# A change to a kernel

A Trainium2 kernel in raw Bass. Each change is traced through the code before it is run; then its result is given, and at the end why.

## The inputs

From the reference program:

~~~python
kernel_name = 'mk_gnn_resnorm_d4_gnn_r8_50d453'
~~~

The reference program's inputs, by name, type and shape:

~~~text
x: float32 [6250, 128]
src: int32 [206250]
dst: int32 [206250]
edge_attr_128: float32 [206250, 128]
edge_type_8: int32 [206250]
L0_gnn_W_emb: float32 [128, 128]
L0_gnn_b_emb: float32 [128]
L0_gnn_bases: float32 [2, 4, 128, 128]
L0_gnn_w_coe: float32 [2, 8, 4]
L0_gnn_self_loop: float32 [2, 128, 128]
L0_gnn_bn_gamma: float32 [2, 128]
L0_gnn_bn_beta: float32 [2, 128]
L0_gnn_bn_mean: float32 [2, 128]
L0_gnn_bn_var: float32 [2, 128]
L2_gnn_W_msg: float32 [128, 128]
L2_gnn_attn_w: float32 [256]
L2_gnn_W_res: float32 [128, 128]
L2_gnn_passthrough_coef: float32 [1]
~~~

## The kernel

This version passes the check below. Parts that the changes do not touch are left out, as marked.

~~~python
from contextlib import ExitStack
import concourse.bass as bass
from concourse import mybir
ALU = mybir.AluOpType
ACT = mybir.ActivationFunctionType
AX = mybir.AxisListType
F32 = mybir.dt.float32
F16 = mybir.dt.float16
BF16 = mybir.dt.bfloat16
I32 = mybir.dt.int32
P = 128
D = 128
NODES, EDGES = 6250, 206250
RELATIONS, BASES, LAYERS = 8, 4, 2
# ... lines 15 to 23 left out
REAL_CHUNKS = -(-EDGES // CHUNK)
PAD_DST = 8192
GROUPS, PER = 7, 5
SLOTS = GROUPS * PER
TILE_STEP = SLOTS * P // CHUNK
WIN = 8
# ... lines 30 to 33 left out
QUARTERS, QW, QCOLS = 4, 32, 10
# ... lines 35 to 39 left out
CELLS = NT + 2
OWN, LEFT = NT, NT + 1
BANK = 512 // QW
BLOCKS = [(b * BANK, min(BANK, NT - b * BANK)) for b in range(-(-NT // BANK))]
BATCH = 4
BATCHES = [range(b, min(b + BATCH, CELLS)) for b in range(0, CELLS, BATCH)]
LASTB = len(BATCHES) - 1
SPIECE = 10
SPIECES = (NT + 1) // SPIECE
REC = 5
TW = RELATIONS * D
GW = 2 * D + RELATIONS
# ... lines 52 to 64 left out
assert (NT + 1) % SPIECE == 0 and LEFT in BATCHES[LASTB] and OWN in BATCHES[LASTB]
# ... lines 66 to 95 left out
def build(nc, ins, out):
# ... lines 97 to 106 left out
    k.table_d = [dram(f"table_{l}", (NPAD * RELATIONS, D)) for l in range(LAYERS)]
# ... lines 108 to 113 left out
    with ExitStack() as ctx:
# ... lines 115 to 117 left out
        both = sb("state_and_spare", [P, 2 * NPAD + NT])
# ... lines 119 to 132 left out
        with ExitStack() as layers:
            inner = lambda name, shape, dt=F32: layers.enter_context(nc.sbuf_tensor(name, shape, dt))
            k.rank8 = inner("rank8", [P, RELATIONS])
            k.iota8 = inner("iota8", [P, RELATIONS])
# ... lines 137 to 139 left out
            k.wr = inner("relation_weights", [P, LAYERS, TW])
# ... lines 141 to 143 left out
            k.norm = inner("norm", [P, NT])
# ... lines 145 to 147 left out
            with ExitStack() as sorted_:
# ... lines 149 to 151 left out
                k.count16 = narrow("count16", [P, NT * QW], F16)
# ... lines 153 to 176 left out
def phase_prepare(nc, k):
    with ExitStack() as ctx:
# ... lines 179 to 206 left out
        tri = sb("earlier", [P, P])
# ... lines 208 to 213 left out
        coe = sb("coe", [P, LAYERS * RELATIONS * BASES])
# ... lines 215 to 264 left out
        def _(e):
# ... lines 266 to 269 left out
            e.iota(lob[:, :], [[QW * QPG, QGROUPS]], base=0, channel_multiplier=QW,
                   allow_small_or_imprecise_dtypes=True).then_inc(consts, 1)
            e.iota(hib[:, :], [[QW * QPG, QGROUPS]], base=QW - 1, channel_multiplier=QW,
# ... lines 273 to 281 left out
            e.iota(k.iota8[:, :], [[1, RELATIONS]], base=0, channel_multiplier=0,
                   allow_small_or_imprecise_dtypes=True).then_inc(consts, 1)
            e.iota(k.rank8[:, :], [[1, RELATIONS]], base=1, channel_multiplier=0,
# ... lines 285 to 290 left out
            e.iota(k.count16[:, :], [[1, NT * QW]], base=0, channel_multiplier=0,
# ... lines 292 to 294 left out
            e.iota(k.tile32[:, :], [[QW, NT]], base=0, channel_multiplier=0,
# ... lines 296 to 303 left out
        def _(e):
            for t, ap in ((wemb[:, :], a["L0_gnn_W_emb"]),
# ... lines 306 to 309 left out
                          *((bn[i][:, :, :], a["L0_gnn_bn_" + n].rearrange("l f -> (l f)").partition_broadcast(P)
                             .rearrange("p (l f) -> p l f", l=LAYERS))
                            for i, n in enumerate(("gamma", "beta", "mean", "var")))):
# ... lines 313 to 316 left out
            with e.Fori(0, NSEG) as tb:
# ... lines 318 to 320 left out
                for i in range(SEG):
# ... lines 322 to 325 left out
                    e.activation(tsb[:, slot, :], pt[:, bass.ds(t & 1, 1), :].rearrange("p a c -> p (a c)"), ACT.Copy)
                    e.activation(k.self_[:, bass.ds(t, 1), :], pse[:, bass.ds(t & 1, 1), 0:D], ACT.Copy)
                    e.drain().then_inc(t_bank, 1)
                    e.wait_ge(t_bank, t + 3)
                    e.dma_start(k.table_d[0][bass.ds(t * (P * RELATIONS), P * RELATIONS), :]
                                .rearrange("(p r) f -> p (r f)", r=RELATIONS), tsb[:, slot, :]).then_inc(t_out[slot], 16)
# ... lines 332 to 334 left out
        def _(e):
# ... lines 336 to 338 left out
            with e.Fori(0, NSEG) as tb:
# ... lines 340 to 346 left out
                for i in range(SEG):
                    t = tb * SEG + i
                    e.wait_ge(t_bank, t + 1)
                    for h in range(2):
                        e.matmul(pt[:, bass.ds(t & 1, 1), h * 512:(h + 1) * 512], ht[:, i * P:(i + 1) * P],
                                 k.wr[:, 0, h * 512:(h + 1) * 512], start=True, stop=True)
# ... lines 353 to 355 left out
        def _(e):
            e.wait_ge(weights_in, 9 * 16)
            for b in range(BASES):
                for l in range(LAYERS):
                    for r in range(RELATIONS):
                        w = k.wr[:, l, r * D:(r + 1) * D]
                        c = coe[:, (l * RELATIONS + r) * BASES + b:(l * RELATIONS + r) * BASES + b + 1]
# ... lines 363 to 372 left out
            for m, op in enumerate((ALU.min, ALU.max)):
# ... lines 374 to 445 left out
def phase_first(nc, k):
    with ExitStack() as ctx:
        sb = lambda name, shape, dt=F32: ctx.enter_context(nc.sbuf_tensor(f"f_{name}", shape, dt))
        pb = lambda name, shape, dt=F32: ctx.enter_context(nc.psum_tensor(f"f_{name}", shape, dt))
# ... lines 450 to 453 left out
        rows = sb("rows", [P, SLOTS, GW])
        hot = sb("hot", [P, SLOTS, P])
        near = sb("near", [P, SLOTS])
        agg = sb("agg", [P, GW])
        small = sb("small", [P, 4, RELATIONS])
# ... lines 459 to 470 left out
        earlier = sb("earlier_hits", [P, QUADS, NT], F16)
        put_row = sb("put_row", [P, QUADS, 3, QW], F16)
# ... lines 473 to 475 left out
        shot = spare16[:, at:at + 2 * BANK * P].rearrange("p (s j c) -> p s j c", s=2, c=P)
# ... lines 477 to 485 left out
        dhot = sb("dhot", [P, NT, QW], F16)
        xhot = sb("xhot", [P, 2, NT * QW], F16)
# ... lines 488 to 492 left out
        acc = pb("acc", [P, 512])
        pm = pb("pm", [P, 512])
        count_up = cells(pb("count_up", [P, 512])[:, :], False)
        eighths = count_up.rearrange("p (j e) -> p j e", e=RELATIONS)[:, :, 0]
        sort = pb("sort", [P, 512])
        kk = pm[:, :].bitcast(F16)[:, 0:3 * P].rearrange("p (x c) -> p x c", x=3)
        cnt = pb("cnt", [P, QUARTERS, 512])
# ... lines 500 to 513 left out
        def _(e):
            with e.Fori(0, NT) as t:
# ... lines 516 to 522 left out
                for g in range(GROUPS):
# ... lines 524 to 529 left out
                    e.dma_start(rows[:, s, D:2 * D],
# ... lines 531 to 533 left out
        def _(e):
            with e.Fori(0, NT) as t:
                for g in range(GROUPS):
# ... lines 537 to 539 left out
                    for j in range(g * PER, (g + 1) * PER):
                        e.indirect_dma_start(
                            out=rows[:, j, 0:D], out_offset=None, in_=k.table_d[0],
# ... lines 543 to 545 left out
        def _(e):
# ... lines 547 to 571 left out
            def place(t):
                e.wait_ge(puts_made, t + 1)
                e.wait_ge(t_sb, t)
                for u in range(QUARTERS):
                    for c in range(QCOLS):
                        a = u * QCOLS + c
                        m = e.matmul(pm[0:CELLS + 1, u * 3 * QW:(u + 1) * 3 * QW], put_col[:, a, :],
                                     put_row[:, a, :, :].rearrange("p x r -> p (x r)"), start=c == 0, stop=c == QCOLS - 1)
                m.then_inc(placed, 1)
            def count(t, b):
                lo, n = BLOCKS[b]
                e.wait_ge(shot_made, t * (len(BLOCKS) + 1) + (b + 2))
                e.wait_ge(cnt_moved, (t * len(BLOCKS) + b) * QUARTERS)
                for i in range(2):
                    for u in range(QUARTERS):
                        q = slice(u * QW, (u + 1) * QW)
                        e.matmul(cnt[:, u, 0:n * QW], shotx[q, i, :], xhot[q, i, lo * QW:(lo + n) * QW],
                                 start=i == 0, stop=False)
                for j in range(n):
                    for u in range(QUARTERS):
                        q = slice(u * QW, (u + 1) * QW)
                        m = e.matmul(cnt[:, u, j * QW:(j + 1) * QW], shot[q, b % 2, j, :], dhot[q, lo + j, :],
# ... lines 594 to 607 left out
            def tile(t, first):
                for g in range(GROUPS):
# ... lines 610 to 614 left out
                    for j in range(g * PER, (g + 1) * PER):
                        m = e.matmul(acc[:, 0:GW], hot[:, j, :], rows[:, j, :], start=j == 0, stop=j == SLOTS - 1)
# ... lines 617 to 649 left out
        def _(e):
# ... lines 651 to 653 left out
            with e.Fori(0, NT) as t:
                e.wait_ge(placed, t + 1)
                e.wait_ge(srow_out, t * 16)
                e.activation(key_t[0:CELLS + 1, :, :].rearrange("c x (u r) -> c u x r", r=QW),
                             pm[0:CELLS + 1, 0:QUARTERS * 3 * QW].rearrange("c (u x r) -> c u x r", u=QUARTERS, x=3),
                             ACT.Copy).then_inc(key_moved, 1)
# ... lines 660 to 667 left out
                e.activation(ht[:, :], pm[:, 0:P], ACT.Copy).then_inc(ht_sb, 1)
                e.wait_ge(t_ps, t + 1)
                e.activation(k.self_[:, bass.ds(t, 1), :], pm[:, P:2 * P], ACT.Copy).then_inc(t_sb, 1)
                e.wait_ge(acc_free, t + 1)
                e.dma_start(k.attr_d[:, bass.ds(t * P, P)], agg[:, D:2 * D]).then_inc(attr_out, 16)
                e.wait_ge(stored, t * 16)
                for b, (lo, n) in enumerate(BLOCKS):
                    e.wait_ge(counted, t * len(BLOCKS) + (b + 3))
                    for u in range(QUARTERS):
                        e.activation(mine[:, lo:lo + n, u * QW:(u + 1) * QW],
                                     cnt[:, u, 0:n * QW].rearrange("p (j d) -> p j d", d=QW), ACT.Copy).then_inc(cnt_moved, 1)
# ... lines 679 to 685 left out
        def _(e):
            quads = lambda ap: ap.rearrange("p (u c) -> p u c", c=QCOLS)
            def hits(t):
# ... lines 689 to 695 left out
                e.scalar_tensor_tensor(target[:, :], wrec[:, :, 3], float(QW), dl[:, :], ALU.mult, ALU.add)
                e.drain()
                e.scalar_tensor_tensor(inw[:, :], dl[:, :], float(QW), inw[:, :], ALU.is_lt, ALU.mult)
# ... lines 699 to 711 left out
            def find_left(t):
# ... lines 713 to 716 left out
                e.tensor_scalar(over[:, :], rank[:, :], float(QW), None, ALU.is_ge)
                e.scalar_tensor_tensor(second[:, :], rank[:, :], 2.0 * QW, own[:, :], ALU.is_lt, ALU.mult)
                e.drain()
                e.tensor_tensor(second[:, :], second[:, :], over[:, :], ALU.mult)
                e.tensor_scalar(jump[:, :], jk[:, :], -1.0, 8.0 * OWN, ALU.mult, ALU.add)
# ... lines 722 to 726 left out
            def columns(t):
                e.wait_ge(placed, t)
                e.scalar_tensor_tensor(slot_row[:, :], second[:, :], -float(QW), rank[:, :], ALU.mult, ALU.add)
# ... lines 730 to 737 left out
            def rows_of_slots(t):
# ... lines 739 to 747 left out
                e.tensor_tensor(put_row[:, :, 0, :], repeat(count_up[:, 0:QW], QUADS), spread(slot_row[:, :], QW), ALU.is_equal)
                e.drain()
                e.tensor_tensor(put_row[:, :, 1, :], put_row[:, :, 0, :], spread(source[:, :], QW), ALU.mult)
                e.tensor_tensor(put_row[:, :, 2, :], put_row[:, :, 0, :], spread(target[:, :], QW), ALU.mult)
                e.drain().then_inc(puts_made, 1)
            def take(t):
                e.wait_ge(ring, t * GROUPS + 2 * GROUPS)
                e.wait_ge(attr_out, t * 16)
                e.tensor_copy(agg[:, :], acc[:, 0:GW])
                e.drain().then_inc(acc_free, 1)
            def close(t):
                norm = k.norm[:, bass.ds(t, 1)]
                count = agg[:, 2 * D:]
# ... lines 761 to 771 left out
                e.reduce_sum(norm, small[:, 2, :], AX.X)
                e.drain()
                e.wait_ge(ht_ps, t)
                e.scalar_tensor_tensor(h[:, :], agg[:, 0:D], norm, k.self_[:, bass.ds(t, 1), :].rearrange("p a f -> p (a f)"),
# ... lines 776 to 785 left out
            def keys(t):
                e.wait_ge(key_out, (t + 1) * 2)
                e.tensor_copy(kdi[:, :], key[:, 2, 0:CELLS])
                e.scalar_tensor_tensor(lrow[:, :], key[:, 0, CELLS:], float(P), key[:, 1, LEFT:LEFT + 1], ALU.mult, ALU.add)
                e.drain()
                e.tensor_scalar(kdi[:, :], kdi[:, :], QW - 1, None, ALU.bitwise_and)
# ... lines 792 to 796 left out
                e.tensor_tensor(extra[:, 0:1], kd[:, OWN:OWN + 1], k.tile32[:, bass.ds(t, 1)], ALU.add)
                e.scalar_tensor_tensor(extra[:, 1:2], key[:, 0, CELLS:], float(QW), kd[:, LEFT:LEFT + 1], ALU.mult, ALU.add)
                e.drain()
                e.wait_ge(counted, t * len(BLOCKS) + 2)
                e.tensor_tensor(dhot[:, :, :], repeat(count_up[:, 0:QW], NT), spread(kd[:, 0:NT], QW), ALU.is_equal)
                for i in range(2):
                    e.tensor_scalar(xhot[:, i, :], k.count16[:, :], extra[:, i:i + 1], None, ALU.is_equal)
                e.tensor_tensor(shotx[:, :, :], repeat(count_up[:, 0:P], 2), spread(key[:, 1, OWN:LEFT + 1], P), ALU.is_equal)\
                 .then_inc(shot_made, 1)
            def sources(t, b):
                if b < len(BLOCKS):
                    lo, n = BLOCKS[b]
                    e.wait_ge(counted, t * len(BLOCKS) + (b + 1))
                    e.tensor_tensor(shot[:, b % 2, 0:n, :], repeat(count_up[:, 0:P], n), spread(key[:, 1, lo:lo + n], P),
# ... lines 811 to 813 left out
            e.memset(key_t[:, :, :], 0.0).then_inc(blank, 1)
            e.wait_ge(ring, GROUPS)
            def tile(t, first):
                if not first:
                    take(t - 1)
                hits(t)
                base = k.tbase[:, bass.ds(t, 1)]
                for g in range(GROUPS):
                    e.wait_ge(rec_in[g], (t + 1) * 16)
                    e.wait_ge(ring, t * GROUPS + (g + 1))
                    s = slice(g * PER, (g + 1) * PER)
                    e.tensor_scalar(near[:, s], recs[:, s, 0], base, None, ALU.add)
                    e.drain()
                    e.tensor_tensor(hot[:, s, :], repeat(count_up[:, 0:P], PER), spread(near[:, s], P), ALU.is_equal)
                    e.tensor_tensor(rows[:, s, 2 * D:], repeat(k.iota8[:, :], PER),
                                    spread(recs[:, s, 3], RELATIONS), ALU.is_equal).then_inc(hot_made, 1)
                    if g == 0 and not first:
                        close(t - 1)
                    if 1 <= g <= QUARTERS:
                        hits_before(t, g - 1)
                    if not first:
                        if g == 1:
                            keys(t - 1)
                        if 1 <= g <= len(BLOCKS):
                            sources(t - 1, g - 1)
                    if g == QUARTERS:
                        find_left(t)
                    if g == QUARTERS + 1:
                        columns(t)
                rows_of_slots(t)
            tile(0, True)
            with e.Fori(1, NT) as t:
                tile(t, False)
            take(NT - 1)
            close(NT - 1)
            keys(NT - 1)
            for b in range(len(BLOCKS)):
                sources(NT - 1, b)
            e.drain()
            e.reduce_max(last[:, 0:1], most_left[:, :], AX.X)
            e.reduce_max(last[:, 1:2], peak[:, :], AX.X)
            e.drain().then_inc(last_made, 1)
            e.wait_ge(last_ps, 1)
            e.tensor_copy(lastr[:, :, :].rearrange("a i p -> a (i p)"), sort[0:1, 0:2 * P])
            e.drain()
            e.reduce_max(lastv[:, 0:1], lastr[:, 0, :], AX.X)
            e.reduce_max(lastv[:, 1:2], lastr[:, 1, :], AX.X)
            e.tensor_copy(lastv[:, 2:3], k.most[:, :])
            e.drain()
            e.tensor_scalar(lastv[:, 0:1], lastv[:, 0:1], float(QW), 2.0 * NARROW_SPAN, ALU.is_ge, ALU.mult)
            e.tensor_scalar(lastv[:, 1:2], lastv[:, 1:2], 1.0 / PEAK, TINY / PEAK, ALU.mult, ALU.max)
            e.drain()
            e.tensor_tensor(lastv[:, 2:3], lastv[:, 2:3], lastv[:, 0:1], ALU.max)
            e.drain().then_inc(scale_made, 1)
            e.tensor_copy(k.most[:, :], lastv[:, 2:3])
            e.wait_ge(scale_ps, 1)
            e.tensor_copy(k.scale[:, 1:2], pm[:, 0:1])
            e.drain()
            e.reciprocal(k.scale[:, 0:1], k.scale[:, 1:2])
def phase_second(nc, k):
    with ExitStack() as ctx:
        sb = lambda name, shape, dt=F32: ctx.enter_context(nc.sbuf_tensor(f"g_{name}", shape, dt))
        pb = lambda name, shape, dt=F32: ctx.enter_context(nc.psum_tensor(f"g_{name}", shape, dt))
        def sem(name):
            k.sems.append(nc.alloc_semaphore(name="g_" + name))
            return k.sems[-1]
        hl = sb("hl", [P, NT, 2 * D], F16)
        rest = sb("rest", [P, SEG, D])
        srow = sb("srow", [P, SPIECES, SPIECE * P], F16)
        shot = sb("shot", [P, SPIECES, SPIECE * P], F16)
        OSLOTS, GSLOTS = 5, 3
        ohot = sb("ohot", [P, OSLOTS, BATCH, RELATIONS * QW], F16)
        grow = sb("grow", [P, GSLOTS, BATCH, 2 * D], F16)
        oslot = lambda b: OSLOTS - 1 if b == LASTB else b % (OSLOTS - 1)
        gslot = lambda b: GSLOTS - 1 if b == LASTB else b % (GSLOTS - 1)
        zsb = sb("zsb", [P, RELATIONS, P])
        lcur = sb("lcur", [P, 1], I32)
        h = sb("h", [P, D])
        pen = sb("pen", [P, NSEG, SW], BF16)
        spare16 = k.spare.rearrange("p t f -> p (t f)").bitcast(F16)
# ... lines 894 to 902 stand in the diff
        stored = [sem(f"stored{g}") for g in range(NSEG)]
        s_made, g_ps, g_sb, o_made, scattered = sem("s_made"), sem("g_ps"), sem("g_sb"), sem("o_made"), sem("scattered")
        z_sb, agg_ps, agg_free = sem("z_sb"), sem("agg_ps"), sem("agg_free")
        idx_made, left_in = sem("idx_made"), sem("left_in")
# ... lines 907 to 912 stand in the diff
        LAST_TURN = NSEG - 1
        PIECE_AT = {0: 0, 1: 1, 4: 2, 6: 3, 9: 4}
        MOVE_AT = (3, 5, 7, 9, 11, 12)
        block = ctx.enter_context(nc.Block())
        def wait_moved(e, t, g):
            if g in BY_ACT:
                e.wait_ge(cd_act, t * len(BY_ACT) + (BY_ACT.index(g) + 1))
            else:
                e.wait_ge(cd_dve, t * len(BY_DVE) + (BY_DVE.index(g) + 1))
        @block.sync
        def _(e):
            def run():
                e.dma_start(k.x[:, :, :], k.ins["x"].rearrange("(t p) f -> p t f", p=P)).then_inc(x_in, 16)
                def piece(t, i):
                    e.dma_start(srow[:, i, :], k.srow_d[bass.ds(t, 1), i * SPIECE:(i + 1) * SPIECE, :]
                                .rearrange("a c p -> (a c p)").partition_broadcast(P)).then_inc(srow_in[i], 16)
                def counts(t, g):
                    e.dma_start(csr[:, g, :], k.cs_d[False][bass.ds(t, 1), :, g * SW:(g + 1) * SW]
                                .rearrange("a p c -> (a p) c")).then_inc(cs_in[g], 16)
                def store(t, g):
                    wait_moved(e, t, g)
                    e.dma_start(k.cd_d[False][bass.ds(t, 1), :, g * SW:(g + 1) * SW].rearrange("a p c -> (a p) c"),
                                cdr[:, g, :]).then_inc(stored[g], 16)
                    e.wait_ge(pen_made, t * NSEG + (g + 1))
                    e.dma_start(k.pen_d[bass.ds(t, 1), :, g * SW:(g + 1) * SW].rearrange("a p c -> (a p) c"),
                                pen[:, g, :]).then_inc(stored[g], 16)
                for i in range(SPIECES):
                    piece(0, i)
                e.wait_ge(hl_made, NSEG)
                e.dma_start(k.hl_d.rearrange("(t p) f -> p t f", p=P), hl[:, :, :]).then_inc(hl_out, 16)
                for g in range(NSEG):
                    counts(0, g)
                def tile(t, final):
                    for g in range(NSEG):
                        if not final and g < SPIECES:
                            e.wait_ge(s_made, t * SPIECES + (g + 1))
                            piece(t + 1, g)
                        if not final:
                            e.wait_ge(turned, t * NSEG + (g + 1))
                            counts(t + 1, g)
                        store(t, g)
                with e.Fori(0, NT - 1) as t:
                    tile(t, False)
                tile(NT - 1, True)
                for g in range(NSEG):
                    e.wait_ge(stored[g], NT * 32)
                e.wait_ge(hl_out, 16)
            only(e, k, False, run)
        @block.gpsimd
        def _(e):
            def run():
                e.wait_ge(hl_out, 16)
                with e.Fori(0, NT) as t:
                    e.wait_ge(idx_made, t + 1)
                    e.wait_ge(scattered, t * NB)
                    e.sem_inc(turn, 1)
                    e.indirect_dma_start(
                        out=grow[:, gslot(LASTB), LEFT - BATCHES[LASTB][0], :], out_offset=None, in_=k.hl_d,
                        in_offset=bass.IndirectOffsetOnAxis(ap=lcur[:, 0:1], axis=0)).then_inc(left_in, 16)
            only(e, k, False, run)
        @block.tensor
# ... lines 974 to 990 stand in the diff
                    if b == 0:
                        e.wait_ge(z_sb, t)
                    for i, c in enumerate(BATCHES[b]):
                        for q in range(2):
                            for u in range(QUARTERS):
                                s = slice(u * QW, (u + 1) * QW)
                                m = e.matmul(zps[:, u, 0:RELATIONS * QW], grow[s, gslot(b), i, q * D:(q + 1) * D],
                                             ohot[s, oslot(b), i, :], start=c == 0 and q == 0, stop=c == LEFT and q == 1)
                    m.then_inc(scattered, 1)
                def turn_counts(t, g):
                    e.wait_ge(cs_in[g], (t + 1) * 16)
                    if g:
                        wait_moved(e, t, g - 1)
                    else:
                        e.wait_ge(cd_dve, t * len(BY_DVE))
                    for i in range(SEG):
                        m = e.transpose(tps[:, i * P:(i + 1) * P], csr[:, g, i * P:(i + 1) * P], k.ident16[:, :])
                    m.then_inc(turned, 1)
                def transform(t):
# ... lines 1010 to 1016 stand in the diff
                    for b in range(1, NB):
                        gather(t, b)
                        scatter(t, b - 1)
                        if b in TURN_AT:
                            turn_counts(t, TURN_AT[b])
                    scatter(t, LASTB)
                    if not final:
                        gather(t + 1, 0)
                    turn_counts(t, LAST_TURN)
                    transform(t)
                e.wait_ge(hl_made, NSEG)
                gather(0, 0)
                with e.Fori(0, NT - 1) as t:
                    tile(t, False)
                tile(NT - 1, True)
            only(e, k, False, run)
        @block.scalar
        def _(e):
# ... lines 1035 to 1045 stand in the diff
                            e.wait_ge(stored[g], t * 32)
                            e.activation(cdr[:, g, :], tps, ACT.Copy).then_inc(cd_act, 1)
                    e.wait_ge(scattered, (t + 1) * NB)
                    e.wait_ge(agg_ps, t)
                    e.activation(zsb[:, :, :].rearrange("p r (u d) -> p u r d", d=QW),
                                 zps[:, :, 0:RELATIONS * QW].rearrange("p u (r d) -> p u r d", d=QW), ACT.Copy).then_inc(z_sb, 1)
                roots(e, k, 1)
            only(e, k, False, run)
        @block.vector
        def _(e):
            def run():
                def split(tb):
                    x = k.spare[:, bass.ts(tb, SEG), :]
                    part = [hl[:, bass.ts(tb, SEG), i * D:(i + 1) * D] for i in range(2)]
                    e.tensor_scalar(part[0], x, k.scale[:, 0:1], None, ALU.mult)
                    e.drain()
                    e.scalar_tensor_tensor(rest[:, :, :], x, k.scale[:, 0:1], part[0], ALU.mult, ALU.subtract)
                    e.drain()
                    e.tensor_copy(part[1], rest[:, :, :])
                    e.drain().then_inc(hl_made, 1)
                def piece(t, i, first):
# ... lines 1067 to 1073 stand in the diff
                        e.wait_ge(scattered, t * NB + (b - (OSLOTS - 1) + 1))
                    elif not first:
                        e.wait_ge(scattered, t * NB - (0 if b == LASTB else OSLOTS - 1 - b))
                    for i, c in enumerate(BATCHES[b]):
                        m = e.tensor_scalar(ohot[:, oslot(b), i, :], k.count16[:, 0:RELATIONS * QW],
                                            k.key_r[:, bass.ds(t, 1), c:c + 1].rearrange("p a c -> p (a c)"), None, ALU.is_equal)
                    m.then_inc(o_made, 1)
                def move_counts(t, g):
                    e.wait_ge(stored[g], t * 32)
                    if g in BY_DVE:
                        e.wait_ge(turned, t * NSEG + (g + 1))
                        e.tensor_copy(cdr[:, g, :], tps)
                        e.drain().then_inc(cd_dve, 1)
                    else:
                        wait_moved(e, t, g)
# ... lines 1089 to 1095 stand in the diff
                    e.drain()
                    e.tensor_tensor(h[:, :], h[:, :], k.bnb[:, 1, :], ALU.add)
                    e.drain()
                    x = k.x[:, bass.ds(t, 1), :].rearrange("p a f -> p (a f)")
                    e.scalar_tensor_tensor(x, h[:, :], 0.0, x, ALU.max, ALU.add)
                    e.drain()
                    tile_stats(e, k, x, t)
                def tile(t, first):
                    e.wait_ge(left_in, t * 16)
                    e.tensor_copy(lcur[:, :], k.lidx[:, bass.ds(t, 1)]).then_inc(idx_made, 1)
                    for b in range(NB):
                        if b in PIECE_AT:
                            piece(t, PIECE_AT[b], first)
                        targets(t, b, first)
                        if b == 1 and not first:
                            move_counts(t - 1, LAST_TURN)
                        if b == OSLOTS - 2 and not first:
                            close(t - 1)
                        if b in MOVE_AT:
                            move_counts(t, MOVE_AT.index(b))
                with e.Fori(0, NSEG) as tb:
                    split(tb)
                e.tensor_scalar(k.norm[:, :], k.norm[:, :], k.scale[:, 1:2], None, ALU.mult)
                e.wait_ge(x_in, 16)
                e.drain()
                tile(0, True)
                with e.Fori(1, NT) as t:
                    tile(t, False)
                move_counts(NT - 1, LAST_TURN)
                close(NT - 1)
                normalize(e, k, 1)
            only(e, k, False, run)
def phase_layer(nc, k, l):
    with ExitStack() as ctx:
        sb = lambda name, shape, dt=F32: ctx.enter_context(nc.sbuf_tensor(f"{name}_{l}", shape, dt))
        pb = lambda name, shape, dt=F32: ctx.enter_context(nc.psum_tensor(f"{name}_{l}", shape, dt))
        def sem(name):
            k.sems.append(nc.alloc_semaphore(name=f"l{l}_{name}"))
            return k.sems[-1]
        first = l == 0
        gw = GW if first else D
        recs = sb("recs", [P, SLOTS, REC])
        rows = sb("rows", [P, SLOTS, gw])
        hot = sb("hot", [P, SLOTS, P])
        near = sb("near", [P, SLOTS])
        agg = sb("agg", [P, gw])
        h = sb("h", [P, D])
        acc = pb("acc", [P, 512])
        rec_in = [sem(f"rec_in{g}") for g in range(GROUPS)]
        gathered = [sem(f"gathered{g}") for g in range(GROUPS)]
        turn = sem("turn")
        count_bank = pb("count_up", [P, 512])
        count_up = cells(count_bank[:, :], False)
        ring, hot_made, acc_free = sem("ring"), sem("hot_made"), sem("acc_free")
        if first:
            wrec = sb("wrec", [P, WPT * WSLOTS, REC])
            key = sb("key", [P, WPT * WSLOTS])
            dloc = sb("dloc", [P, WPT * WSLOTS])
            inw = sb("inw", [P, WPT * WSLOTS])
            wlo = sb("wlo16", [P, WPT * WSLOTS])
            whot = sb("whot", [P, 4, WSLOTS, P], F16)
            wkey = sb("wkey", [P, 4, WSLOTS, WC], F16)
            both_rows = lambda w: cells(k.pair.rearrange("p a t f -> p (a t f)"), w).rearrange("p (a c) -> p a c", a=2)
            small = sb("small", [P, 4, RELATIONS])
            best = sb("best", [P, 1])
            ht = sb("ht", [P, P])
            tsb = sb("tsb", [P, TW])
            wps = pb("wps", [P, WBANKS, 512])
            pm = pb("pm", [P, 512])
            pt = pb("pt", [P, 1024])
            attr_in = [sem(f"attr_in{g}") for g in range(GROUPS)]
            wrec_in, keys_made, whot_made = sem("wrec_in"), sem("keys_made"), sem("whot_made")
            self_in = sem("self_in")
            counted, moved, stored, summed = sem("counted"), sem("moved"), sem("stored"), sem("summed")
            h_made, ht_ps, ht_sb = sem("h_made"), sem("ht_ps"), sem("ht_sb")
            t_ps, t_sb, t_out = sem("t_ps"), sem("t_sb"), sem("t_out")
        else:
            room = sb("csr", [P, NPAD])
            segments = lambda ap, w: cells(ap, w).rearrange("p (g c) -> p g c", g=NSEG)
            csr = {w: segments(room[:, :], w) for w in (True, False)}
            cdr = {w: segments(k.spare.rearrange("p t f -> p (t f)"), w) for w in (True, False)}
            pen = sb("pen", [P, NSEG, SW], BF16)
            banks = pb("tps", [P, 3, 1024])
# ... lines 1179 to 1184 left out
        def rounds(e, body, before=None, after=None, wide=False):
            done = counter(e, f"rounds_{l}_{wide}")
            with e.Fori(0, NT) as t:
# ... lines 1188 to 1190 left out
                with e.Fori(0, span, WIN_STEP * TILE_STEP) as r:
                    body(t, r, e.snap(done, min_val=0, max_val=1 << 20))
                    e.reg_add(done, done, 1)
                if after:
                    after(t)
            return e.snap(done, min_val=0, max_val=1 << 20)
        @block.sync
        def _(e):
            def run():
# ... lines 1200 to 1210 left out
                def body(t, r, b, wide):
                    if first:
                        for q in range(WPT):
                            lo = e.value_load(k.wlo[0:1, bass.ds(t * QUARTERS + q * WIN // QW, 1)], min_val=0, max_val=REAL_CHUNKS)
                            e.reg_mov(wch, lo)
# ... lines 1216 to 1224 left out
                    for g in range(GROUPS):
# ... lines 1226 to 1231 left out
                        if first:
                            e.dma_start(rows[:, s, D:2 * D],
# ... lines 1234 to 1248 left out
        def _(e):
            def run():
                def body(t, r, b):
                    for g in range(GROUPS):
# ... lines 1253 to 1255 left out
                        for j in range(g * PER, (g + 1) * PER):
                            e.indirect_dma_start(
                                out=rows[:, j, 0:D], out_offset=None, in_=k.table_d[l],
# ... lines 1259 to 1263 left out
        def _(e):
            def run():
# ... lines 1266 to 1272 left out
                def body(t, r, b, wide):
                    q = 0
                    for g in range(GROUPS):
# ... lines 1276 to 1288 left out
                        for j in range(g * PER, (g + 1) * PER):
                            m = e.matmul(acc[:, 0:gw], hot[:, j, :], rows[:, j, :], start=j == 0, stop=j == SLOTS - 1)
                        m.then_inc(ring, 1)
                        if not first:
                            continue
# ... lines 1294 to 1301 left out
                def after(t):
# ... lines 1303 to 1306 left out
                    for i in range(2):
                        e.matmul(pt[:, i * 512:(i + 1) * 512], ht[:, :], k.wr[:, 1, i * 512:(i + 1) * 512],
# ... lines 1309 to 1315 left out
        def _(e):
            def run():
                if first:
                    e.sem_inc(moved, WBANKS)
                def body(t, r, b, wide):
                    if not first:
                        for g in range(GROUPS):
# ... lines 1323 to 1325 left out
                            e.activation(cdr[wide][:, g, :], tps[wide][g % 3], ACT.Copy).then_inc(moved, 1)
# ... lines 1327 to 1334 left out
                    for q in range(WPT):
                        e.wait_ge(counted, b * WPT + (q + 1 + 4))
                        e.activation(mine.rearrange("p (c d) -> p c d", d=P)[:, :, q * WIN:(q + 1) * WIN],
                                     wps[:, q % WBANKS, 0:WC].rearrange("p (c w) -> p c w", w=WIN), ACT.Copy).then_inc(moved, 1)
# ... lines 1339 to 1342 left out
                def after(t):
                    e.wait_ge(ht_ps, t + 1)
                    e.activation(ht[:, :], pm[:, 0:P], ACT.Copy).then_inc(ht_sb, 1)
                    e.wait_ge(t_ps, t + 1)
                    e.wait_ge(t_out, t * 16)
                    e.activation(tsb[:, :], pt[:, :], ACT.Copy)
                    e.activation(k.self_[:, bass.ds(t, 1), :], pm[:, P:2 * P], ACT.Copy).then_inc(t_sb, 1)
                    e.wait_ge(t_sb, t + 1)
                    e.dma_start(k.table_d[1][bass.ts(t, P * RELATIONS), :].rearrange("(p r) f -> p (r f)", r=RELATIONS),
# ... lines 1352 to 1365 left out
        def _(e):
            def run():
# ... lines 1368 to 1372 left out
                def before(t):
                    e.memset(agg[:, :], 0.0)
# ... lines 1375 to 1390 left out
                def body(t, r, b, wide):
# ... lines 1392 to 1395 left out
                    for g in range(GROUPS):
# ... lines 1397 to 1402 left out
                        if first:
                            m = e.tensor_tensor(rows[:, s, 2 * D:], repeat(k.iota8[:, :], PER),
                                                spread(recs[:, s, 3], RELATIONS), ALU.is_equal)
                        m.then_inc(hot_made, 1)
                        if not first:
# ... lines 1408 to 1410 left out
                            continue
# ... lines 1412 to 1421 left out
                    e.tensor_tensor(agg[:, :], agg[:, :], acc[:, 0:gw], ALU.add).then_inc(acc_free, 1)
# ... lines 1423 to 1429 left out
                def after(t):
                    e.drain()
                    norm = k.norm[:, bass.ds(t, 1)]
                    if first:
                        count = agg[:, 2 * D:]
                        e.tensor_scalar(small[:, 0, :], count, 1.0, None, ALU.max)
                        e.scalar_tensor_tensor(small[:, 1, :], count, 0.0, k.rank8[:, :], ALU.is_gt, ALU.mult)
                        e.tensor_copy(k.attr[:, bass.ds(t, 1), :].rearrange("p a f -> p (a f)"), agg[:, D:2 * D])
# ... lines 1438 to 1446 left out
                        e.reduce_sum(norm, small[:, 2, :], AX.X)
                        e.drain()
                        e.wait_ge(ht_ps, t)
                    e.scalar_tensor_tensor(h[:, :], agg[:, 0:D], norm, k.self_[:, bass.ds(t, 1), :].rearrange("p a f -> p (a f)"),
# ... lines 1451 to 1476 left out
def normalize(e, k, nth, made=None, rows=None):
# ... lines 1478 to 1481 left out
    x = (k.x if rows is None else rows)[:, :, :]
# ... lines 1483 to 1487 left out
def phase_sum_to_source(nc, k):
    with ExitStack() as ctx:
# ... lines 1490 to 1526 left out
        def _(e):
            e.sem_inc(used, SEG)
            def batch(wide, h, tb, start, stop):
                for i in range(SEG):
# ... lines 1531 to 1539 left out
                    for q, w in enumerate(weights):
# ... lines 1541 to 1564 left out
        def _(e):
            def program(wide):
                for h in range(2):
                    e.wait_ge(used, SEG + (h + 1) * NT)
                    for s in range(NSEG // 2, NSEG):
                        e.activation(total[:, h * HALF + s * HSEG:h * HALF + (s + 1) * HSEG], acc[:, s, 0:HSEG], ACT.Copy,
# ... lines 1571 to 1601 left out
def phase_attention(nc, k):
    with ExitStack() as ctx:
        sb = lambda name, shape, dt=F32: ctx.enter_context(nc.sbuf_tensor("a_" + name, shape, dt))
        pb = lambda name, shape, dt=F32: ctx.enter_context(nc.psum_tensor("a_" + name, shape, dt))
# ... lines 1606 to 1644 left out
        psum = pb("psum", [P, 8, 512])
# ... lines 1646 to 1698 left out
        def _(e):
# ... lines 1700 to 1722 left out
            with e.Fori(0, NSEG) as tg:
# ... lines 1724 to 1730 left out
                for first, lo, hi in ((True, 0, 1), (False, 1, NSEG)):
                    with ExitStack() as loop:
                        hb = 0 if first else loop.enter_context(e.Fori(lo, hi))
# ... lines 1734 to 1743 left out
        def _(e):
            e.wait_ge(weights_in, 5 * 16)
            e.activation(sig[:, :], coef[:, :], ACT.Exp, scale=-1.0).then_inc(coef_exp, 1)
            with e.Fori(0, NSEG) as tb:
                e.wait_ge(xt_ps, tb + 1)
                e.wait_ge(msg_ps, tb * SEG)
                e.activation(xt, bank2(0)[:, 0:SW], ACT.Copy).then_inc(xt_sb, 1)
                e.wait_ge(frow_ps, tb + 1)
                e.activation(frow[:, bass.ts(tb, SW)].rearrange("p (s c) -> p s c", s=2), psum[:, 2:4, 0:SW // 2], ACT.Copy)\
                 .then_inc(frow_sb, 1)
                for i in range(SEG):
                    e.wait_ge(msg_ps, tb * SEG + (i + 1))
                    e.activation(k.msg[:, bass.ds(tb * SEG + i, 1), 0:D].rearrange("p a f -> p (a f)"),
                                 psum[:, 4 + i % 4, 0:D], ACT.Copy).then_inc(msg_act, 1)
            e.wait_ge(msg_dve, NT)
            for i, factor in enumerate((LEAKY, -LEAKY, 1 - LEAKY)):
                e.activation(leaky_from[:, i, :], score[:, 0, :], ACT.Copy, scale=factor).then_inc(sig_made, 1)
            e.wait_ge(sig_made, 3)
            with e.Fori(0, NSEG) as tg:
                e.wait_ge(uv_made, tg + 1)
                e.activation(leaky_to, bank2(2)[:, 0:SW], ACT.Copy).then_inc(leaky_moved, 1)
# ... lines 1765 to 1982 left out
~~~

## The check

Each version is built for the chip and then run in the instruction-level simulator with its race detector on. The run must end, and the outputs must be finite and agree with the reference within bounds. A version can fail by a data race, a semaphore race, a deadlock, NaN or inf, wrong values, a read of memory that it has not written, or a refusal by the build. The simulator fills memory that was never written with NaN and refuses most reads of bytes that still belong to an earlier tile. The race detector takes semaphore waits and drains, with what follows from them, as order. Queue order serves between TensorE's matmuls and transposes, except in the row-tile case below; on another engine it does not order a compute instruction's write after an earlier compute instruction's read, whatever the distance. It also counts as data races, when nothing orders them, two engines on one PSUM bank and 32-partition quadrant, reads included; two matmuls from different row tiles of one tiling mode into one bank and quadrant; and two Pool instructions in which different Q7 cores both read or both write the same 16 partitions, the cores being counted from each operand's start partition. A wait on an engine's compute instruction covers its earlier compute instructions. Most reads of SBUF or PSUM bytes last written under another tensor's name are refused, padding included.

## Change 1, to the kernel above

~~~diff
--- before.py
+++ after.py
@@ -894,9 +894,10 @@
         csr = spare16[:, 0:NPAD].rearrange("p (g c) -> p g c", g=NSEG)
         cdr = spare16[:, NPAD:].rearrange("p (g c) -> p g c", g=NSEG)
         zps = pb("zps", [P, QUARTERS, 512])
-        gps = pb("gps", [P, 2, 512])
+        GBANKS = 3
+        gps = pb("gps", [P, GBANKS, 512])
         tps = pb("tps", [P, 512])[:, :].bitcast(F16)[:, 0:SW]
-        agg = pb("agg", [P, 512])
+        agg = zps[:, 0, RELATIONS * QW:RELATIONS * QW + D]
         x_in, hl_made, hl_out = sem("x_in"), sem("hl_made"), sem("hl_out")
         srow_in = [sem(f"srow_in{i}") for i in range(SPIECES)]
         cs_in = [sem(f"cs_in{g}") for g in range(NSEG)]
@@ -907,6 +908,9 @@
         turned, cd_act, cd_dve, pen_made = sem("turned"), sem("cd_act"), sem("cd_dve"), sem("pen_made")
         turn = sem("turn")
         NB = len(BATCHES)
+        PAIRS = [(c, min(c + 2, LEFT)) for c in range(0, LEFT, 2)]
+        NPAIR = len(PAIRS)
+        pairs = lambda b: [h for h, (lo, hi) in enumerate(PAIRS) if lo in BATCHES[b]]
         BY_ACT = (1, 3, 5)
         BY_DVE = (0, 2, 4, 6)
         TURN_AT = {1: 0, 3: 1, 5: 2, 7: 3, 9: 4, 11: 5}
@@ -974,17 +978,16 @@
         def _(e):
             def run():
                 def gather(t, b):
-                    e.wait_ge(g_sb, t * NB + b)
                     e.wait_ge(s_made, t * SPIECES + (min(BATCHES[b][-1], OWN) // SPIECE + 1))
-                    for i, c in enumerate(BATCHES[b]):
-                        if c == LEFT:
-                            continue
-                        rows = hl[:, bass.ds(t, 1), :].rearrange("p a f -> p (a f)") if c == OWN else hl[:, c, :]
-                        m = e.matmul(gps[:, i // 2, i % 2 * 2 * D:(i % 2 + 1) * 2 * D],
-                                     shot[:, c // SPIECE, c % SPIECE * P:(c % SPIECE + 1) * P], rows, start=True, stop=True)
-                    m.then_inc(g_ps, 1)
+                    for h in pairs(b):
+                        e.wait_ge(g_sb, t * NPAIR + (h - GBANKS + 1 if 0 < h - GBANKS + 1 else 0))
+                        for c in range(*PAIRS[h]):
+                            rows = hl[:, bass.ds(t, 1), :].rearrange("p a f -> p (a f)") if c == OWN else hl[:, c, :]
+                            m = e.matmul(gps[:, h % GBANKS, c % 2 * 2 * D:(c % 2 + 1) * 2 * D],
+                                         shot[:, c // SPIECE, c % SPIECE * P:(c % SPIECE + 1) * P], rows, start=True, stop=True)
+                        m.then_inc(g_ps, 1)
                 def scatter(t, b):
-                    e.wait_ge(g_sb, t * NB + (b + 1))
+                    e.wait_ge(g_sb, t * NPAIR + (pairs(b)[-1] + 1))
                     e.wait_ge(o_made, t * NB + (b + 1))
                     if b == LASTB:
                         e.wait_ge(left_in, (t + 1) * 16)
@@ -1010,7 +1013,7 @@
                     e.wait_ge(z_sb, t + 1)
                     e.wait_ge(agg_free, t)
                     for r in range(RELATIONS):
-                        m = e.matmul(agg[:, 0:D], zsb[:, r, :], k.wr[:, 1, r * D:(r + 1) * D],
+                        m = e.matmul(agg, zsb[:, r, :], k.wr[:, 1, r * D:(r + 1) * D],
                                      start=r == 0, stop=r == RELATIONS - 1)
                     m.then_inc(agg_ps, 1)
                 def tile(t, final):
@@ -1035,11 +1038,11 @@
             def run():
                 with e.Fori(0, NT) as t:
                     for b in range(NB):
-                        e.wait_ge(g_ps, t * NB + (b + 1))
                         e.wait_ge(scattered, t * NB + (b - (GSLOTS - 1) + 1 if GSLOTS - 1 <= b < LASTB else 0))
-                        n = len([c for c in BATCHES[b] if c != LEFT])
-                        e.activation(grow[:, gslot(b), 0:n, :], gps[:, :, :].rearrange("p a (i f) -> p (a i) f", i=2)[:, 0:n, :],
-                                     ACT.Copy).then_inc(g_sb, 1)
+                        for h in pairs(b):
+                            e.wait_ge(g_ps, t * NPAIR + (h + 1))
+                            e.activation(grow[:, gslot(b), PAIRS[h][0] % BATCH:(PAIRS[h][1] - 1) % BATCH + 1, :],
+                                         gps[:, h % GBANKS, :].rearrange("p (i f) -> p i f", i=2), ACT.Copy).then_inc(g_sb, 1)
                         if TURN_AT.get(b) in BY_ACT:
                             g = TURN_AT[b]
                             e.wait_ge(turned, t * NSEG + (g + 1))
@@ -1067,7 +1070,7 @@
                     done = next(b for b in range(NB) if min((i + 1) * SPIECE - 1, OWN) in BATCHES[b])
                     e.wait_ge(srow_in[i], (t + 1) * 16)
                     if not first:
-                        e.wait_ge(g_ps, t * NB - (NB - done - 1))
+                        e.wait_ge(g_ps, t * NPAIR - (NPAIR - 1 - pairs(done)[-1]))
                     e.tensor_scalar(shot[:, i, :], srow[:, i, :], k.pcol1[:, 0:1], None, ALU.is_equal).then_inc(s_made, 1)
                 def targets(t, b, first):
                     if OSLOTS - 1 <= b < LASTB:
@@ -1089,7 +1092,7 @@
                     e.tensor_scalar(pen[:, g, :], cdr[:, g, :], 0.0, FAR, ALU.is_equal, ALU.mult).then_inc(pen_made, 1)
                 def close(t):
                     e.wait_ge(agg_ps, t + 1)
-                    e.scalar_tensor_tensor(h[:, :], agg[:, 0:D], k.norm[:, bass.ds(t, 1)],
+                    e.scalar_tensor_tensor(h[:, :], agg, k.norm[:, bass.ds(t, 1)],
                                            k.self_[:, bass.ds(t, 1), :].rearrange("p a f -> p (a f)"), ALU.mult, ALU.add)
                     e.drain().then_inc(agg_free, 1)
                     e.tensor_tensor(h[:, :], h[:, :], k.bns[:, 1, :], ALU.mult)
~~~

### Trace

1. The hunks, in order.
- Hunk 1: `gps` grows from 2 to 3 PSUM banks (`GBANKS = 3`). `agg` stops being its own tensor and becomes `zps[:, 0, 256:384]`, since `RELATIONS * QW` = 256 and D = 128.
- Hunk 2: new `PAIRS`, `NPAIR`, `pairs(b)`.
- Hunk 3: TensorE `gather` works per pair into bank `h % 3`, with a new `g_sb` wait and one `g_ps` increment per pair. `scatter` waits on `g_sb` in pair units.
- Hunk 4: `transform` accumulates into the new `agg`.
- Hunk 5: ScalarE copies one `gps` bank per pair into `grow`, with `g_ps` and `g_sb` in pair units.
- Hunk 6: the VectorE `piece` wait on `g_ps` is recounted.
- Hunk 7: VectorE `close` reads the new `agg`.

2. Constants. The line for NT is left out. 6250 nodes in tiles of 128 give NT = 49, which fits `(NT + 1) % SPIECE == 0` and the five entries of `PIECE_AT`. Then OWN = 49, LEFT = 50, CELLS = 51, NB = 13, LASTB = 12, and `BATCHES[12]` = 48..50. `PAIRS` = (0,2)..(48,50), NPAIR = 25. `pairs(b)` = [2b, 2b+1] for b < 12 and `pairs(12)` = [24].

3. PSUM space. `zps` 4 banks + `gps` 3 + `tps` 1 = 8 banks, the same total as 4 + 2 + 1 + 1 before. It fits exactly. Each `zps[:, u, :]` is 512 fp32, one bank, so `agg` lies in the bank of `zps[:, 0]`, bytes 1024 to 1536. The name is `zps` for writer and reader, and `transform` writes those bytes before `close` reads them (`agg_ps >= t + 1`).

4. Does a gather overwrite a `gps` bank that ScalarE still reads? Pair h waits `g_sb >= 25t + (h - 2)` for h ≥ 3. Pair h − 3 uses the same bank, and its copy brings `g_sb` to 25t + h − 2. For t = 0, h = 3: wait 1, the copy of pair 0, bank 0. For h = 24: wait 25t + 22, the copy of pair 21, bank 0. For h = 0, 1, 2 the wait is 25t, which covers every copy of the previous tile, pair 24 in bank 0 included. All three banks are guarded.

5. The ScalarE copy. It waits `g_ps >= 25t + h + 1`, incremented by the last matmul of pair h. The Trainium skill (TensorE: Matmul & The Clock Gate) states that matmuls complete in program order, so both halves are written. The destination slice for h = 2b is 0:2, for h = 2b+1 it is 2:4, and for h = 24 it is `48 % 4 : 49 % 4 + 1` = 0:2. Shapes are [P, 2, 256] on both sides. Slot 2 of the last batch remains the gather DMA's. The `scattered` wait guarding `grow` still precedes the copies. `scatter(t, b)` waits `g_sb >= 25t + 2b + 2`, or 25t + 25 for b = 12, which are the copies of its own batch.

6. `piece`. For i = 0 cell 9 lies in batch 2, `pairs(2)[-1]` = 5, and the wait is 25t − 19 = 25(t−1) + 6: pair 5 of the previous tile done, past pair 4 that reads cells 8 and 9. For i = 4, done = 12 and the wait is 25t. The writes to `shot` follow the reads.

7. Deadlock? TensorE order is gather(0), gather(1), scatter(0), gather(2). Pair 3 needs the copy of pair 0, which needs only `g_ps >= 1`. Gather(2) needs copies of pairs 1 and 2; ScalarE's batch 1 copies wait `scattered >= 13t`, already met. ScalarE's batch 2 waits `scattered >= 13t + 1`, and scatter(0) is issued before gather(2). After batch 1 `TURN_AT.get(1)` = 0 is not in `BY_ACT`. After batch 3 ScalarE waits for `turned` of g = 1, issued after scatter(2), which of ScalarE's copies needs only those of batch 2; gather(4) comes later. `gather(t + 1, 0)` waits 25(t+1), as scatter(t, 12) did. No cycle forms. Both semaphores have a single incrementing engine.

8. `transform` writing into the bank of `zps[:, 0]`. It waits `z_sb >= t + 1`, so ScalarE's read of `zps` for tile t is over, and `agg_free >= t` covers the previous read of `agg`. ScalarE's next read of `zps` waits `agg_ps >= t`, placed after the previous transform, and `scattered >= (t + 1) * NB`. For tile t+1 that is scatter(t+1, 12), which needs `o_made` of batch 12, issued on VectorE after `close(t)` at b = 3 and its drain. ScalarE and VectorE therefore stay apart on this bank.

9. Accumulation bits. The Trainium skill (PSUM — Partial Sum Buffer) states that a first matmul clears the bits, not the data, over the whole bank. Transform's `start=r == 0` comes after the scatter group ended, and the next scatter group opens with `start=c == 0 and q == 0`. That start leaves columns 256:384 intact as data. Values survive.

10. Does `scatter(t+1, ·)` write bank 0 while VectorE reads `agg` in `close(t)`? For u = 0 the matmul writes `zps[:, 0, 0:256]`, all 128 partitions, in the bank that holds `agg`. The waits of `scatter(t+1, 0)` are `g_sb >= 25(t+1) + 2`, `o_made >= 13(t+1) + 1` and `z_sb >= t + 1`. None is `agg_free`. On VectorE, `tile(1, False)` issues `targets(1, 0)`, `targets(1, 1)`, `targets(1, 2)`, `targets(1, 3)` and only then `close(0)`, because `b == OSLOTS - 2` means b = 3. So `o_made` reaches 14 to 17 before the read of `agg`, and scatter(1, 0..3) have no path from that read.

11. The other direction. `close(0)` waits `agg_ps >= 1`, which covers TensorE up to `transform(0)`; scatter(1, 0) follows it. `targets(1, b)` for b ≤ 3 waits `scattered >= 13 − (4 − b)`, the previous tile. `move_counts(0, 6)` at b = 1 waits `turned >= 7`, from `turn_counts(0, 6)` before the transform. `move_counts(1, 0)` comes after `close` at b = 3. `piece(1, 0)` and `piece(1, 1)` wait on `g_ps` values 6 and 10, from tile 0. Nothing places scatter(1, 0) before the read. The first scatter ordered after it is scatter(1, 4), through `o_made >= 18`.

12. The Trainium skill (PSUM — Partial Sum Buffer) states that two engines on one bank and quadrant collide even at disjoint columns, and the check counts exactly that. With `agg` in its own bank the pair was harmless; now a TensorE write and a VectorE read share bank 0 of `zps` on all four quadrants, unordered, from t = 1 onward.

13. Weighing. Space, `gps` rotation, `grow`, `shot` and the semaphore counts close in steps 3 to 7, and values hold by step 9. The one fault is the bank conflict of steps 10 to 12, between scatter(1, 0..3) and `close(0)`, with no ordering in the printed lines on any schedule. The forecast is a data race on the PSUM bank of `zps[:, 0]`, met in the second tile of `phase_second`.

Verdict before the run: it fails with a data race (chance of passing: 6 in 100).

### Result

The version failed with a data race.

~~~text
PsumBankConflict: PSUM bank conflict (core 0): PE WRITE(g_zps) and the earlier DVE READ(g_zps) both use PSUM bank 0, partitions 0-31, and nothing orders them: the earlier instruction is DVE instruction #4497 and engine PE is only synchronized with DVE instructions through #4481.
Prior Instruction I-4703 : DVE TensorScalarPtr out=[dt.float32@g_h_set:[[128, 128], [1, 128]]] in=[dt.float32@g_zps_set+256:[[2048, 128], [1, 128]], dt.float32@norm_set:R[DVE_tmp_4706][[49, 128], [1, 1]], dt.float32@self_term_set:R[DVE_tmp_4712][[6272, 128], [1, 128]]] op0=AluOpType.mult reverse0=False op1=AluOpType.add reverse1=False apply_transpose=False is_tensor_scalar_addr=False is_scalar_tensor_tensor=True is_tensor_tensor_scan=False negate_second_output=False 
Current Instruction I-2912 :  PE Matmult wait:S[g_z_sb]>=R[PE_PE_run_fori_2883_i_snap_2886] out=[dt.float32@g_zps_set:[[2048, 128], [1, 256]]] in=[dt.float16@g_ohot_set:[[5120, 32], [1, 256]], dt.float16@g_grow_set:[[3072, 32], [1, 128]]] start_tensor_calc=True stop_tensor_calc=False tile_size=(32, 128) tile_position=(0, 0) 
~~~

## Trying a fix

Steps 10 to 12 found it: the DVE read of `g_zps_set+256` is `close`'s read of `agg`, and the PE Matmult on `g_zps_set` with `start_tensor_calc=True` is `scatter(t, 0)`, whose `z_sb` wait leaves DVE known only through #4481, short of #4497.

~~~diff
--- before.py
+++ after.py
@@ -994,4 +994,5 @@
                     if b == 0:
                         e.wait_ge(z_sb, t)
+                        e.wait_ge(agg_free, t)
                     for i, c in enumerate(BATCHES[b]):
                         for q in range(2):
~~~

`agg_free >= t` means that `close(t - 1)` has drained, so no `zps` write of tile t meets its read. The risk is deadlock: VectorE reaches that `close` at b = 3. Before it, `targets` for b ≤ 3, `piece` 0 and 1 and `move_counts(t - 1, 6)` need only work of tile t - 1 from TensorE. ScalarE's next `zps` read becomes ordered too. A fault hidden in left-out lines remains a small risk. Chance of passing: 91 in 100.

The patched version passed the check.

The run confirms that the added wait closes the conflict without a deadlock; the patched version was not run on a chip. It cures the fault and keeps the fold and the pair rotation. It gives up the overlap of `scatter(t, 0..2)` with VectorE's work up to `close(t - 1)`. Issuing `close(t - 1)` before `targets(t, 0)`, so that the `o_made` wait of `scatter(t, 0)` covers it, is another place to mend, untested. The forecast's "becomes ordered too" is false: step 8 shows that read already ordered.

## Why change 1 failed

The rule that decides the case is the one that step 12 takes from the Trainium skill: two engines on one bank and quadrant collide even at disjoint columns. Before the change `agg` had a bank of its own, so the same late `close` was harmless. A chip would be harmed too when the accesses overlap, with `PSUM_COLLISION` and wrong reads (not run).

The trace in hindsight. Step 10 decided it, and the message names its pair.

The window was overstated. Step 10, "scatter(1, 0..3) have no path from that read", step 11, "The first scatter ordered after it is scatter(1, 4)", and step 13, "scatter(1, 0..3)", are false. `turn_counts(1, 1)` precedes scatter(1, 3) on TensorE and waits `cd_dve >= 5`, raised by `move_counts(1, 0)` after `close(0)`. The unordered scatters are (1, 0..2), and scatter(1, 3) is the first ordered one.

Step 2 inferred NT = 49 from a left-out line; the message's `norm_set` row of 49 confirms it. The first run stopped at the conflict, so the remaining checks are supported only by the patched version's pass.

To carry over. When a PSUM tensor is folded into the unused columns of another tensor's bank, list every engine access to that bank and check that any two from different engines on one 32-partition quadrant, reads included, are ordered through semaphores, directly or by way of other engines, those of the next loop trip included.
